# A change to a kernel

A Trainium2 kernel in Tile for eight cores. Each change is traced through the code before it is run; then its result is given, and at the end why.

## The inputs

From the reference program:

~~~python
kernel_name = 'mk_decoder_preln_d1_seqx_r4_de9f5f'
~~~

The reference program's inputs, by name, type and shape, before any split over the cores:

~~~text
x: bfloat16 [16, 128, 256]
ctx_512: bfloat16 [16, 128, 128]
L0_attn_Wq: bfloat16 [8, 16, 256, 64]
L0_attn_bq: bfloat16 [8, 16, 64]
L0_attn_Wk: bfloat16 [8, 16, 256, 64]
L0_attn_bk: bfloat16 [8, 16, 64]
L0_attn_Wv: bfloat16 [8, 16, 256, 64]
L0_attn_bv: bfloat16 [8, 16, 64]
L0_attn_Wo: bfloat16 [8, 1024, 256]
L0_attn_bo: bfloat16 [8, 256]
L0_attn_ln1_s: bfloat16 [8, 256]
L0_attn_ln1_b: bfloat16 [8, 256]
L0_attn_W1: bfloat16 [8, 256, 1024]
L0_attn_b1: bfloat16 [8, 1024]
L0_attn_W2: bfloat16 [8, 1024, 256]
L0_attn_b2: bfloat16 [8, 256]
L0_attn_ln2_s: bfloat16 [8, 256]
L0_attn_ln2_b: bfloat16 [8, 256]
L0_xattn_Wq: bfloat16 [256, 256]
L0_xattn_bq: bfloat16 [256]
L0_xattn_Wk: bfloat16 [128, 256]
L0_xattn_bk: bfloat16 [256]
L0_xattn_Wv: bfloat16 [128, 256]
L0_xattn_bv: bfloat16 [256]
L0_xattn_Wo: bfloat16 [256, 256]
L0_xattn_bo: bfloat16 [256]
L0_ffn_gate_w: bfloat16 [8, 256]
L0_ffn_shared_gate: bfloat16 [512, 256]
L0_ffn_shared_up: bfloat16 [512, 256]
L0_ffn_shared_down: bfloat16 [256, 512]
L0_ffn_r_gate: bfloat16 [8, 512, 256]
L0_ffn_r_up: bfloat16 [8, 512, 256]
L0_ffn_r_down: bfloat16 [8, 256, 512]
~~~

## The kernel

This version passes the check below. Parts that the changes do not touch are left out, as marked.

~~~python
from contextlib import ExitStack
import concourse.bass as bass
import concourse.tile as tile
from concourse import mybir
from concourse.masks import make_identity
from concourse.kernels.custom_comms.mesh import tile_mesh_allgather_device
A = mybir.AluOpType
AF = mybir.ActivationFunctionType
F32 = mybir.dt.float32
BF = mybir.dt.bfloat16
X = mybir.AxisListType.X
NL = 8
# ... lines 13 to 19 left out
def kernel(tc, ins, outs):
    nc = tc.nc
    ins = {k: v[:] for k, v in ins.items()}
    outs = [o[:] for o in outs]
    with (
        nc.allow_low_precision(reason="bf16 matmul operands"),
        tc.tile_pool(name="const", bufs=1) as cp,
        tc.tile_pool(name="wts", bufs=2) as wp,
        tc.tile_pool(name="act", bufs=2) as ap,
        tc.tile_pool(name="moe", bufs=1) as mp,
# ... lines 30 to 33 left out
def body(tc, nc, ins, outs, cp, wp, ap, mp, es):
    V, S, G, T, D = nc.vector, nc.scalar, nc.gpsimd, nc.tensor, nc.sync
    P = {}
    def pools(k):
        if k:
            es.pop_all().close()
        if k:
            P["acc"] = es.enter_context(tc.tile_pool(name="ps3", bufs=1, space=bass.MemoryType.PSUM))
        P["ps"] = es.enter_context(tc.tile_pool(name=f"ps{k}", bufs=5 if k else 6, space=bass.MemoryType.PSUM))
        P["ps2"] = es.enter_context(tc.tile_pool(name=f"psb{k}", bufs=2, space=bass.MemoryType.PSUM))
    pools(0)
    def big():
        return P["ps"].tile([128, 512], F32, name="big")
    def small(shape, dt=F32):
        return P["ps2"].tile(shape, dt, name="sm")
    def bigx(shape, dt=F32):
        return P["ps"].tile(shape, dt, name="big")
# ... lines 51 to 65 left out
    def load_w(l, w, part):
# ... lines 67 to 74 left out
        else:
            t = wp.tile([128, 2, 1024], BF, name="W1")
            D.dma_start(t[:], ins["L0_attn_W1"][l].rearrange("(t p) n -> p t n", p=128))
            w["W1"] = t
# ... lines 79 to 131 left out
    def tp(xh):
        pt = small([128, 2, 128], BF)
# ... lines 134 to 164 left out
    def pcols():
        pcol_ps = small([128, 128], BF)
# ... lines 167 to 193 left out
    x1, x2, X_ = {}, {}, {0: {}, 1: {}}
# ... lines 195 to 206 left out
    def pfK(c, b, l, w):
# ... lines 208 to 210 left out
    def pfQ(c, b, l, w):
        c["q"] = prefF(16 + l, brow)
    @op
    def pfW(c, b, l, w):
# ... lines 215 to 250 left out
    def sa(c, b, l, w):
        c["s"] = small([128, 16])
# ... lines 253 to 259 left out
    def sk(c, b, l, w):
        c["sk"] = ap.tile([128, 8], F32, name="sk")
        V.tensor_scalar_max(c["sk"][:], c["s"][:, 0:8], 1e-30)
    @op
    def lng(c, b, l, w):
        c["lng"] = ap.tile([128, 8], F32, name="lng")
        S.activation(c["lng"][:], c["sk"][:], AF.Ln, scale=1e6)
    @op
    def LG(c, b, l, w):
        S.preload_act_table_set(GELU)
    @op
    def LE(c, b, l, w):
# ... lines 272 to 282 left out
    def z2(c, b, l, w, j):
        c["z2", j] = ap.tile([128, 4, 128], F32, name="z2")
        G.tensor_tensor(c["z2", j][:], c["zs", j][:].rearrange("p (a t) -> p a t", a=4),
                        c["lng"][:, 4 * j:4 * j + 4].unsqueeze(2).broadcast_to([128, 4, 128]), A.add)
# ... lines 287 to 295 left out
    def rk(c, b, l, w):
        c["rk"] = ap.tile([128, 8], F32, name="rk")
        V.reciprocal(c["rk"][:], c["sk"][:])
    @op
    def c1(c, b, l, w):
        c["c1"] = ap.tile([128, 8], F32, name="c1")
        V.scalar_tensor_tensor(c["c1"][:], c["s"][:, 8:16], 0.5, c["rk"][:], A.mult, A.mult)
    @op
    def ch(c, b, l, w):
        c["ch"] = ap.tile([128, 8], F32, name="ch")
        V.tensor_add(c["ch"][:], c["c1"][:], bvh[:, l * 8:(l + 1) * 8])
    @op
    def cb(c, b, l, w):
        c["chb"] = ap.tile([128, 3], BF, name="chb")
        V.tensor_add(c["chb"][:], c["c1"][:, 5:8], bvh[:, l * 8 + 5:l * 8 + 8])
    @opj(range(8))
    def at(c, b, l, w, f):
# ... lines 313 to 315 left out
        if f < 4:
            G.tensor_scalar(o, i, 1.0, c["ch"][:, f:f + 1], A.add, A.mult)
        elif f == 4:
            V.scalar_tensor_tensor(o, i, 1.0, c["ch"][:, 4:5].broadcast_to([128, 128]), A.add, A.mult)
        else:
            S.activation(o, i, AF.Copy, scale=c["ch"][:, f:f + 1])
    @op
    def yob(c, b, l, w):
        c["yo"] = small([128, 256])
        c["nw"] = 0
        mm(c["yo"][:], sel(32 + l), brow2[:, 0:256], start=True, stop=False)
    @op
    def yo(c, b, l, w):
        for f in range(5, 8):
            mm(c["yo"][:], c["chb"][:, f - 5:f - 4].broadcast_to([128, 128]), w["Wo"][:, f, :], start=False, stop=False)
        c["nw"] += 1
    @opj(range(8))
    def w(c, b, l, w, f):
        c["nw"] += 1
        mm(c["yo"][:], c["att"][:, f, :], w["Wo"][:, f, :], start=False, stop=(c["nw"] == 9))
    @op
    def gx(c, b, l, w):
        c["gx"] = ap.tile([128, 256], F32, name="g", bufs=3)
        S.activation(c["gx"][:], c["yo"][:], AF.Gelu_apprx_tanh)
# ... lines 340 to 372 left out
    O["ex"] = lambda c, b, l, w: c.update(x2T=evac(c["pt"]))
    def ey(c, b, l, w):
        xT[b] = evac(c["pt"])
    O["ey"] = ey
    @opj((0, 1))
    def W_(c, b, l, w, j):
        mainF(c["hp"][j], w["W1"], c["x2T"], j)
    for j_ in (0, 1):
        O[f"W{j_}"] = O[f"W_{j_}"]
    def gh(j, i):
        def f(c, b, l, w):
            if "h" not in c:
                c["h"] = ap.tile([128, 8, 128], BF, name="hT")
            S.activation(c["h"][:, j * 4 + 2 * i:j * 4 + 2 * i + 2, :],
                         c["hp"][j][:].rearrange("p (a t) -> p a t", a=4)[:, 2 * i:2 * i + 2, :], AF.Gelu_apprx_tanh)
        return f
    def yh(j, i):
        def f(c, b, l, w):
            for q in (4 * j + 2 * i, 4 * j + 2 * i + 1):
                c["ny"] += 1
                mm(c["y"][:], c["h"][:, q, :], w["W2"][:, q, :], start=False, stop=(c["ny"] == 8))
        return f
    @op
    def yb(c, b, l, w):
        c["y"] = small([128, 256])
        c["ny"] = 0
        mm(c["y"][:], sel(40 + l), brow2[:, 0:256], start=True, stop=False)
    for j_ in range(2):
        for i_ in range(2):
            O[f"g{j_}{'ab'[i_]}"] = gh(j_, i_)
            O[f"y{j_}{'ab'[i_]}"] = yh(j_, i_)
    @op
    def gy(c, b, l, w):
        c["gy"] = ap.tile([128, 256], F32, name="g", bufs=3)
        S.activation(c["gy"][:], c["y"][:], AF.Gelu_apprx_tanh)
    @op
    def x1_(c, b, l, w):
        x1[b] = ap.tile([128, 256], F32, name="x1")
        V.scalar_tensor_tensor(x1[b][:], c["lt"][:], c["rs"][:], x0b[b][:], A.mult, A.add)
    def bs(c, b, l, w):
        bn(c, x1[b][:], 1e-5)
        ag(c)
    def ps(c, b, l, w):
        pw(c)
        X_[b]["st"] = (c["mv"], c["rs"])
    O["x1"], O["bs"], O["ps"] = O["x1"] if "x1" in O else x1_, bs, ps
    extras = {}
    def run_extra(n, slot):
        for f in extras.get((n, slot), ()):
            f()
    kblk, vaug, XW = {}, {}, {}
    pc2 = cp.tile([128, 128], F32, name="pc2")
    identf = cp.tile([128, 128], F32, name="identf")
    prio = cp.tile([128, 8], F32, name="prio")
    nms = [cp.tile([128, 128], BF, name=f"nm{b}") for b in range(2)]
    scps = [cp.tile([128, 128], BF, name=f"scp{b}") for b in range(2)]
    hmask = cp.tile([128, 8], F32, name="hmask")
    rows2 = cp.tile([128, 128], BF, name="rows2")
    x0b = {}
    def xdma():
        G.memset(rows2[:], 0.0)
        for i, n in enumerate(("bq", "bk", "bv")):
            D.dma_start(rows2[2 * i:2 * i + 2, :], ins["L0_xattn_" + n].rearrange("(r c) -> r c", c=128))
        for kt in range(2):
            D.dma_start(rows2[8 + 8 * kt:16 + 8 * kt, :], ins["L0_ffn_gate_w"][:, kt * 128:(kt + 1) * 128])
        for nm_, shp, src in (("ctx", [128, 2, 128], ins["ctx_512"].rearrange("b p d -> p b d")),
                              ("xwk", [128, 256], ins["L0_xattn_Wk"]),
                              ("xwv", [128, 256], ins["L0_xattn_Wv"]),
                              ("xwq", [128, 2, 256], ins["L0_xattn_Wq"].rearrange("(t p) n -> p t n", p=128)),
                              ("xwo", [128, 2, 256], ins["L0_xattn_Wo"].rearrange("(t p) n -> p t n", p=128))):
            t = cp.tile(shp, BF, name=nm_)
            D.dma_start(t[:], src)
            XW[nm_] = t
    def xmisc():
        hm1 = cp.tile([128, 8], F32, name="hm1")
        G.memset(hm1[:], 1.0)
        G.affine_select(out=hm1[:], in_=hm1[:], pattern=[[-16, 8]], compare_op=A.is_ge, fill=0.0, base=0, channel_multiplier=1)
        G.affine_select(out=hmask[:], in_=hm1[:], pattern=[[16, 8]], compare_op=A.is_ge, fill=0.0, base=15, channel_multiplier=-1)
        G.tensor_copy(identf[:], ident[:])
        for e in range(8):
            G.memset(prio[:, e:e + 1], float(8 - e))
        for b in range(2):
            G.memset(nms[b][:], 0.0)
            G.memset(scps[b][:], 0.0)
        p2 = bigx([128, 128], BF)
        T.transpose(p2[:], rows2[:], ident[:])
        V.tensor_copy(pc2[:], p2[:])
    cTs = {}
    def xctx(b):
        cps = bigx([128, 128], BF)
        T.transpose(cps[:], XW["ctx"][:, b, :], ident[:])
        cT = ap.tile([128, 128], BF, name="cT")
        V.tensor_copy(cT[:], cps[:])
        cTs[b] = cT
    def xk(b, t):
        kp = bigx([128, 128])
        mm(kp[:], XW["xwk"][:, t * 128:(t + 1) * 128], cTs[b][:], start=True, stop=True)
        kT = ap.tile([128, 128], F32, name="kT")
        V.tensor_scalar_add(kT[:], kp[:], pc2[:, 2 + t:3 + t])
        kb = cp.tile([128, 8, 128], BF, name=f"kblk{b}{t}")
        G.tensor_mul(kb[:], kT[:].unsqueeze(1).broadcast_to([128, 8, 128]), hmask[:].unsqueeze(2).broadcast_to([128, 8, 128]))
        kblk[b, t] = kb
    def xv(b):
        va = cp.tile([128, 16, 17], BF, name=f"vaug{b}")
        G.memset(va[:], 1.0)
        vp = bigx([128, 256])
        mm(vp[:], cTs[b][:], XW["xwv"][:], start=True, stop=True)
        V.tensor_copy(va[:, :, 0:16], vp[:].rearrange("p (h d) -> p h d", h=16))
        vaug[b] = va
    def mkx0b(b):
        t = ap.tile([128, 256], F32, name="x0b")
        G.tensor_add(t[:], W[NL - 1]["lnb"][:, 3, :], x0[:, b, :])
        x0b[b] = t
    EW = []
    def loadT(t, src, colsn):
        return [lambda kt=kt: D.dma_start_transpose(t[:, kt, :], src[:, kt * 128:(kt + 1) * 128]) for kt in range(colsn // 128)]
    hold = {}
    def expert_w(e):
        p = ("L0_ffn_shared_gate", "L0_ffn_shared_up", "L0_ffn_shared_down") if e == 0 else ("L0_ffn_r_gate", "L0_ffn_r_up", "L0_ffn_r_down")
        sg, su, sd = (ins[n] if e == 0 else ins[n][e - 1] for n in p)
        if e < 5:
            gu = mp.tile([128, 4, 512], BF, name=f"gu{e}")
            wd = mp.tile([128, 4, 256], BF, name=f"dd{e}")[:]
        else:
            gu = wp.tile([128, 4, 512], BF, name=("Wk", "Wq", "Wv", "Wo")[e - 5])
            if e % 2:
                hold["d"] = wp.tile([128, 8, 256], BF, name="W1" if e == 5 else "W2")
            wd = hold["d"][:, 0:4, :] if e % 2 else hold["d"][:, 4:8, :]
        wg, wu = gu[:, 0:2, :], gu[:, 2:4, :]
        EW.append((wg, wu, wd))
        return loadT(wg, sg, 256) + loadT(wu, su, 256) + loadT(wd, sd, 512)
    tq = []
    def early(k):
        def go():
            for _ in range(k):
                if not tq and len(EW) < 5:
                    tq.extend(expert_w(len(EW)))
                if tq:
                    tq.pop(0)()
        return go
    def late():
        for e in range(len(EW), 9):
            tq.extend(expert_w(e))
        while tq:
            tq.pop(0)()
    ex = extras
    ex[0, "dma"] = [xdma]
    for n in range(2, 14):
        ex[n, "dma"] = [early(4)]
    ex[14, "dma"] = [late]
    ex[2, "end"] = [xmisc]
    ex[3, "end"] = [lambda: xctx(0), lambda: xk(0, 0)]
    ex[4, "end"] = [lambda: xctx(1), lambda: xk(0, 1)]
    ex[5, "end"] = [lambda: xk(1, 0), lambda: xv(0)]
# ... lines 527 to 601 stand in the diff
            for k in range(3):
                load_w(n // 2 + 1, W[n // 2 + 1], k)
        run_extra(n, "dma")
    begin(0)
    for name in order:
        o, n = name.split(":")
        n = int(n)
        if name == "sa:0":
            pcols()
        O[o](C[n], n % 2, n // 2, W[n // 2])
        if o == "zx":
            run_extra(n, "end")
            if n + 1 < 2 * NL:
                begin(n + 1)
    pools(1)
    accs = P["acc"].tile([128, 2, 256], F32, name="acc")
    def warm(n):
        for _ in range(n):
            mm(accs[:].rearrange("p a d -> p (a d)"), ident[:], brow2[:, 0:512], start=True, stop=True)
    K = {}
    XS = {"A": X_[0], "B": X_[1]}
    def stats_v(z, eps):
        st = sts[eps].pop(0)
        sts[eps].append(st)
        V.bn_stats(st[:, 0:6], z)
        mv = ap.tile([128, 2], F32, name="mv", bufs=6)
        V.bn_aggr(mv[:], st[:])
        return mv
    def stats_p(mv):
        rs = ap.tile([128, 1], F32, name="rs", bufs=6)
        G.tensor_tensor(rs[:], mv[:, 1:2], mhalf[:], A.pow)
        return rs
    def sb(name, shape, dt=F32, **kw):
        return ap.tile(shape, dt, name=name, **kw)
    s, lw = XS["B"], W[NL - 1]
    lb = lw["lnb"]
    def bz():
        s["z"] = stt[1]["z"]
        s["mv"] = stats_v(s["z"][:], 1e-6)
    def bp():
        s["rs"] = stats_p(s["mv"])
    def bl():
        s["lt"] = ln_a(s["z"][:], s["mv"], 0, lb)
    def bx():
        s["xh"] = ln_b(s["lt"], s["rs"], 0, lb)
    def bt():
        s["pt"] = tp(s["xh"])
    def be():
        xT[1] = evac(s["pt"])
    def br():
        res[1] = resid(s["lt"], s["rs"], 0, lb)
    def bh():
        s["hp"] = prefF(24 + NL - 1, brow2)
    def bm(j):
        mainF(s["hp"][j], lw["W1"], xT[1], j)
    def bg(j):
        if j == 0:
            s["h"] = sb("hT", [128, 8, 128], BF)
        S.activation(s["h"][:, j * 4:(j + 1) * 4, :], s["hp"][j][:].rearrange("p (a t) -> p a t", a=4), AF.Gelu_apprx_tanh)
    def by(j):
        if j == 0:
            s["y2"] = small([128, 256])
            mm(s["y2"][:], sel(40 + NL - 1), brow2[:, 0:256], start=True, stop=False)
        for f in range(4 * j, 4 * j + 4):
            mm(s["y2"][:], s["h"][:, f, :], lw["W2"][:, f, :], start=False, stop=(f == 7))
    def gy():
        s["gy"] = sb("g", [128, 256], bufs=3)
        S.activation(s["gy"][:], s["y2"][:], AF.Gelu_apprx_tanh)
    def bz2():
        z = sb("z", [128, 256], bufs=4)
        V.tensor_add(z[:], s["gy"][:], res[1][:])
        s["z"] = z
    def bs2():
        s["mv"] = stats_v(s["z"][:], 1e-6)
    def bl2():
        s["lt"] = ln_a(s["z"][:], s["mv"], 2, lb)
    def bx1():
        t = sb("x1", [128, 256])
        V.scalar_tensor_tensor(t[:], s["lt"][:], s["rs"][:], x0b[1][:], A.mult, A.add)
        x1[1] = t
    def bst():
        s["mv"] = stats_v(x1[1][:], 1e-5)
    def bps():
        s["st"] = (s["mv"], stats_p(s["mv"]))
    K.update(bz=bz, bp=bp, bl=bl, bx=bx, bt=bt, be=be, br=br, bh=bh, bm0=lambda: bm(0), bm1=lambda: bm(1),
             bg0=lambda: bg(0), bg1=lambda: bg(1), by0=lambda: by(0), by1=lambda: by(1), gy=gy, bz2=bz2, bs2=bs2,
# ... lines 688 to 695 left out
    def batch(p, b):
# ... lines 697 to 703 left out
        def _():
            s["xh"] = xhat(x1[b][:], *s["st"])
# ... lines 706 to 712 left out
        def _():
            s["qp"] = small([128, 2, 128])
# ... lines 715 to 738 left out
        def _():
            s["np"] = small([128, 128], BF)
# ... lines 741 to 752 left out
        def ex(g):
            s["pT", g] = sb("pT", [128, 512], BF, bufs=4)
            S.activation(s["pT", g][:], s["s2", g][:], AF.Exp, scale=0.25)
        def av(g):
            if g == 0:
                s["av"] = small([128, 16, 17])
            for h in range(4):
                mm(s["av"][:, g * 4 + h, :], s["pT", g][:, h * 128:(h + 1) * 128], vaug[b][:, g * 4 + h, :], start=True, stop=True)
        for g in range(4):
            K[f"{p}s2{g}"] = lambda g=g: s2(g)
            K[f"{p}ex{g}"] = lambda g=g: ex(g)
# ... lines 764 to 773 left out
        def _():
            s["op"] = small([128, 2, 128], BF)
# ... lines 776 to 785 left out
        def _():
            s["yx"] = small([128, 256])
# ... lines 788 to 791 left out
        def _():
            x2[b] = sb("x2", [128, 256])
            V.tensor_add(x2[b][:], s["yx"][:], x1[b][:])
# ... lines 795 to 797 left out
        @put("p2")
# ... lines 799 to 805 left out
        def _():
            s["pf"] = small([128, 2, 128])
# ... lines 808 to 818 left out
        def _():
            s["lg"] = small([128, 8])
# ... lines 821 to 842 left out
        def _():
            s["sp"] = small([128, 128], BF)
            T.transpose(s["sp"][:], scps[b][:], ident[:])
        @put("sT")
        def _():
            s["scT"] = sb("scT", [128, 128], BF)
            V.tensor_copy(s["scT"][:], s["sp"][:])
            s["xes"] = [wp.tile([128, 4, 2, 128], BF, name=("W1", "W2")[b] if q else ("Wq", "Wk")[b]) for q in range(2)]
# ... lines 851 to 905 left out
    order = (
        "bz Axh bh w4 bl Atp w1 Aev Aq Aqa bp br bx bt be Asc10 "
        "bm0 bg0 Aqv Asc00 Amx10 Asc11 bm1 bg1 Amx11 Asc01 Amx00 by0 by1 gy EL Amx01 "
        "Ang Anp w1 Anm As21 Aex1 As20 As23 As22 Aex0 Aav0 Aav1 bz2 bs2 bp2 bl2 "
        "bx1 bst bps Aex3 Aav3 w1 Aex2 Aav2 w3 Ars Ao Aop Bxh Aoa Btp Aov "
        "Ay Bev Ax2 Ab2 Bq w1 Bqa Bsc10 w1 Bqv Bsc00 Bsc01 Bmx10 Ap2 Axn Bmx00 "
        "Apf Axf Axb Bmx01 Bsc11 w1 Bmx11 Alg Am Au0 Bng Ae2 Bnp w1 Bnm Bs21 "
# ... lines 913 to 927 left out
~~~

## The check

Each version is built for the chip and then run in the instruction-level simulator with its race detector on. The run must end, and the outputs must be finite and agree with the reference within bounds. A version can fail by a data race, a semaphore race, a deadlock, NaN or inf, wrong values, a read of memory that it has not written, or a refusal by the build. The simulator fills memory that was never written with NaN and refuses most reads of bytes that still belong to an earlier tile. Tile gives a tile its slot at its first write; tiles of one tag take their slots in the order in which the code first writes them, while other ready work may be reordered; a deadlock over slots is found when the kernel is built.

## Change 1, to the kernel above

~~~diff
--- before.py
+++ after.py
@@ -527,75 +527,75 @@
     ex[6, "end"] = [lambda: xk(1, 1), lambda: xv(1)]
     ex[14, "end"] = [lambda: mkx0b(0), lambda: mkx0b(1)]
     order = (
-        "pfK:0 pfQ:0 K0:0 e0:0 K1:0 ph0:0 e1:0 ph1:0 Q0:0 Q1:0 a0:0 a1:0 lq0:0 V0:0 lq1:0 sa:0 sb:0 pp0:0 sk:0 zs0:0 "
-        "V1:0 lng:0 LG:0 sp0:0 zs1:0 z20:0 pp1:0 z21:0 rk:0 th0:0 sp1:0 pfK:1 c1:0 ch:0 cb:0 yob:0 at0:0 yo:0 th1:0 at1:0 "
-        "at2:0 at5:0 at4:0 w1:0 w0:0 at3:0 at6:0 w2:0 w5:0 at7:0 w3:0 w6:0 w4:0 w7:0 pfQ:1 gx:0 K0:1 LE:1 zx:0 bx:0 "
-        "K1:1 agx:0 Q0:1 lx:0 px:0 e0:1 Q1:1 hx:0 qx:0 e1:1 V0:1 ph0:1 a0:1 tx:0 ph1:1 a1:1 sa:1 pp0:1 lq0:1 sb:1 "
-        "pfW:0 lq1:1 sk:1 ex:0 V1:1 zs0:1 lng:1 LG:1 sp0:1 W0:0 zs1:1 z20:1 W1:0 pp1:1 yb:0 rx:0 rk:1 g0a:0 sp1:1 g0b:0 "
-        "y0a:0 c1:1 g1a:0 z21:1 ch:1 y0b:0 cb:1 g1b:0 y1a:0 th0:1 y1b:0 pfK:2 gy:0 at0:1 th1:1 yob:1 zy:0 at1:1 yo:1 at2:1 "
-        "by:0 at5:1 w1:1 w0:1 at3:1 at6:1 w2:1 agy:0 at4:1 w5:1 at7:1 py:0 ly:0 w3:1 w6:1 w4:1 w7:1 hy:0 qy:0 gx:1 "
-        "ty:0 LE:2 zx:1 pfQ:2 ey:0 bx:1 K0:2 agx:1 lx:1 px:1 K1:2 e0:2 Q0:2 hx:1 qx:1 e1:2 ph0:2 Q1:2 a0:2 ry:0 "
-        "ph1:2 V0:2 a1:2 tx:1 lq0:2 sa:2 pp0:2 sb:2 pfW:1 lq1:2 sk:2 V1:2 ex:1 zs0:2 lng:2 LG:2 sp0:2 W0:1 zs1:2 z20:2 "
-        "W1:1 pp1:2 yb:1 g0a:1 rx:1 rk:2 sp1:2 g0b:1 y0a:1 g1a:1 c1:2 z21:2 y0b:1 ch:2 g1b:1 cb:2 y1a:1 th0:2 y1b:1 pfK:3 "
-        "gy:1 at0:2 th1:2 yob:2 zy:1 at1:2 yo:2 at2:2 by:1 at5:2 w1:2 w0:2 at3:2 at6:2 w2:2 agy:1 at4:2 w5:2 at7:2 py:1 "
-        "ly:1 w3:2 w6:2 w4:2 w7:2 hy:1 qy:1 gx:2 ty:1 LE:3 zx:2 pfQ:3 ey:1 bx:2 K0:3 agx:2 lx:2 px:2 K1:3 e0:3 "
-        "Q0:3 hx:2 qx:2 e1:3 ph0:3 Q1:3 a0:3 ry:1 ph1:3 V0:3 a1:3 tx:2 lq0:3 sa:3 pp0:3 sb:3 pfW:2 lq1:3 sk:3 V1:3 "
-        "ex:2 zs0:3 lng:3 LG:3 sp0:3 W0:2 zs1:3 z20:3 W1:2 pp1:3 yb:2 g0a:2 rx:2 rk:3 sp1:3 g0b:2 y0a:2 g1a:2 c1:3 z21:3 "
-        "y0b:2 ch:3 g1b:2 cb:3 y1a:2 th0:3 y1b:2 pfK:4 gy:2 at0:3 th1:3 yob:3 zy:2 at1:3 yo:3 at2:3 by:2 at5:3 w1:3 w0:3 "
-        "at3:3 at6:3 w2:3 agy:2 at4:3 w5:3 at7:3 py:2 ly:2 w3:3 w6:3 w4:3 w7:3 hy:2 qy:2 gx:3 ty:2 LE:4 zx:3 pfQ:4 "
-        "ey:2 bx:3 K0:4 agx:3 lx:3 px:3 K1:4 e0:4 Q0:4 hx:3 qx:3 e1:4 ph0:4 Q1:4 a0:4 ry:2 ph1:4 V0:4 a1:4 tx:3 "
-        "lq0:4 sa:4 pp0:4 sb:4 pfW:3 lq1:4 sk:4 V1:4 ex:3 zs0:4 lng:4 LG:4 sp0:4 W0:3 zs1:4 z20:4 W1:3 pp1:4 yb:3 g0a:3 "
-        "rx:3 rk:4 sp1:4 g0b:3 y0a:3 g1a:3 c1:4 z21:4 y0b:3 ch:4 g1b:3 cb:4 y1a:3 th0:4 y1b:3 pfK:5 gy:3 at0:4 th1:4 yob:4 "
-        "zy:3 at1:4 yo:4 at2:4 by:3 at5:4 w1:4 w0:4 at3:4 at6:4 w2:4 agy:3 at4:4 w5:4 at7:4 py:3 ly:3 w3:4 w6:4 w4:4 "
-        "w7:4 hy:3 qy:3 gx:4 ty:3 LE:5 zx:4 pfQ:5 ey:3 bx:4 K0:5 agx:4 lx:4 px:4 K1:5 e0:5 Q0:5 hx:4 qx:4 e1:5 "
-        "ph0:5 Q1:5 a0:5 ry:3 ph1:5 V0:5 a1:5 tx:4 lq0:5 sa:5 pp0:5 sb:5 pfW:4 lq1:5 sk:5 V1:5 ex:4 zs0:5 lng:5 LG:5 "
-        "sp0:5 W0:4 zs1:5 z20:5 W1:4 pp1:5 yb:4 g0a:4 rx:4 rk:5 sp1:5 g0b:4 y0a:4 g1a:4 c1:5 z21:5 y0b:4 ch:5 g1b:4 cb:5 "
-        "y1a:4 th0:5 y1b:4 pfK:6 gy:4 at0:5 th1:5 yob:5 zy:4 at1:5 yo:5 at2:5 by:4 at5:5 w1:5 w0:5 at3:5 at6:5 w2:5 agy:4 "
-        "at4:5 w5:5 at7:5 py:4 ly:4 w3:5 w6:5 w4:5 w7:5 hy:4 qy:4 gx:5 ty:4 LE:6 zx:5 pfQ:6 ey:4 bx:5 K0:6 agx:5 "
-        "lx:5 px:5 K1:6 e0:6 Q0:6 hx:5 qx:5 e1:6 ph0:6 Q1:6 a0:6 ry:4 ph1:6 V0:6 a1:6 tx:5 lq0:6 sa:6 pp0:6 sb:6 "
-        "pfW:5 lq1:6 sk:6 V1:6 ex:5 zs0:6 lng:6 LG:6 sp0:6 W0:5 zs1:6 z20:6 W1:5 pp1:6 yb:5 g0a:5 rx:5 rk:6 sp1:6 g0b:5 "
-        "y0a:5 g1a:5 c1:6 z21:6 y0b:5 ch:6 g1b:5 cb:6 y1a:5 th0:6 y1b:5 pfK:7 gy:5 at0:6 th1:6 yob:6 zy:5 at1:6 yo:6 at2:6 "
-        "by:5 at5:6 w1:6 w0:6 at3:6 at6:6 w2:6 agy:5 at4:6 w5:6 at7:6 py:5 ly:5 w3:6 w6:6 w4:6 w7:6 hy:5 qy:5 gx:6 "
-        "ty:5 LE:7 zx:6 pfQ:7 ey:5 bx:6 K0:7 agx:6 lx:6 px:6 K1:7 e0:7 Q0:7 hx:6 qx:6 e1:7 ph0:7 Q1:7 a0:7 ry:5 "
-        "ph1:7 V0:7 a1:7 tx:6 lq0:7 sa:7 pp0:7 sb:7 pfW:6 lq1:7 sk:7 V1:7 ex:6 zs0:7 lng:7 LG:7 sp0:7 W0:6 zs1:7 z20:7 "
-        "W1:6 pp1:7 yb:6 g0a:6 rx:6 rk:7 sp1:7 g0b:6 y0a:6 g1a:6 c1:7 z21:7 y0b:6 ch:7 g1b:6 cb:7 y1a:6 th0:7 y1b:6 pfK:8 "
-        "gy:6 at0:7 th1:7 yob:7 zy:6 at1:7 yo:7 at2:7 by:6 at5:7 w1:7 w0:7 at3:7 at6:7 w2:7 agy:6 at4:7 w5:7 at7:7 py:6 "
-        "ly:6 w3:7 w6:7 w4:7 w7:7 hy:6 qy:6 gx:7 ty:6 LE:8 zx:7 pfQ:8 ey:6 bx:7 K0:8 agx:7 lx:7 px:7 K1:8 e0:8 "
-        "Q0:8 hx:7 qx:7 e1:8 ph0:8 Q1:8 a0:8 ry:6 ph1:8 V0:8 a1:8 tx:7 lq0:8 sa:8 pp0:8 sb:8 pfW:7 lq1:8 sk:8 V1:8 "
-        "ex:7 zs0:8 lng:8 LG:8 sp0:8 W0:7 zs1:8 z20:8 W1:7 pp1:8 yb:7 g0a:7 rx:7 rk:8 sp1:8 g0b:7 y0a:7 g1a:7 c1:8 z21:8 "
-        "y0b:7 ch:8 g1b:7 cb:8 y1a:7 th0:8 y1b:7 pfK:9 gy:7 at0:8 th1:8 yob:8 zy:7 at1:8 yo:8 at2:8 by:7 at5:8 w1:8 w0:8 "
-        "at3:8 at6:8 w2:8 agy:7 at4:8 w5:8 at7:8 py:7 ly:7 w3:8 w6:8 w4:8 w7:8 hy:7 qy:7 gx:8 ty:7 LE:9 zx:8 pfQ:9 "
-        "ey:7 bx:8 K0:9 agx:8 lx:8 px:8 K1:9 e0:9 Q0:9 hx:8 qx:8 e1:9 ph0:9 Q1:9 a0:9 ry:7 ph1:9 V0:9 a1:9 tx:8 "
-        "lq0:9 sa:9 pp0:9 sb:9 pfW:8 lq1:9 sk:9 V1:9 ex:8 zs0:9 lng:9 LG:9 sp0:9 W0:8 zs1:9 z20:9 W1:8 pp1:9 yb:8 g0a:8 "
-        "rx:8 rk:9 sp1:9 g0b:8 y0a:8 g1a:8 c1:9 z21:9 y0b:8 ch:9 g1b:8 cb:9 y1a:8 th0:9 y1b:8 pfK:10 gy:8 at0:9 th1:9 yob:9 "
-        "zy:8 at1:9 yo:9 at2:9 by:8 at5:9 w1:9 w0:9 at3:9 at6:9 w2:9 agy:8 at4:9 w5:9 at7:9 py:8 ly:8 w3:9 w6:9 w4:9 "
-        "w7:9 hy:8 qy:8 gx:9 ty:8 LE:10 zx:9 pfQ:10 ey:8 bx:9 K0:10 agx:9 lx:9 px:9 K1:10 e0:10 Q0:10 hx:9 qx:9 e1:10 "
-        "ph0:10 Q1:10 a0:10 ry:8 ph1:10 V0:10 a1:10 tx:9 lq0:10 sa:10 pp0:10 sb:10 pfW:9 lq1:10 sk:10 V1:10 ex:9 zs0:10 lng:10 LG:10 "
-        "sp0:10 W0:9 zs1:10 z20:10 W1:9 pp1:10 yb:9 g0a:9 rx:9 rk:10 sp1:10 g0b:9 y0a:9 g1a:9 c1:10 z21:10 y0b:9 ch:10 g1b:9 cb:10 "
-        "y1a:9 th0:10 y1b:9 pfK:11 gy:9 at0:10 th1:10 yob:10 zy:9 at1:10 yo:10 at2:10 by:9 at5:10 w1:10 w0:10 at3:10 at6:10 w2:10 agy:9 "
-        "at4:10 w5:10 at7:10 py:9 ly:9 w3:10 w6:10 w4:10 w7:10 hy:9 qy:9 gx:10 ty:9 LE:11 zx:10 pfQ:11 ey:9 bx:10 K0:11 agx:10 "
-        "lx:10 px:10 K1:11 e0:11 Q0:11 hx:10 qx:10 e1:11 ph0:11 Q1:11 a0:11 ry:9 ph1:11 V0:11 a1:11 tx:10 lq0:11 sa:11 pp0:11 sb:11 "
-        "pfW:10 lq1:11 sk:11 V1:11 ex:10 zs0:11 lng:11 LG:11 sp0:11 W0:10 zs1:11 z20:11 W1:10 pp1:11 yb:10 g0a:10 rx:10 rk:11 sp1:11 g0b:10 "
-        "y0a:10 g1a:10 c1:11 z21:11 y0b:10 ch:11 g1b:10 cb:11 y1a:10 th0:11 y1b:10 pfK:12 gy:10 at0:11 th1:11 yob:11 zy:10 at1:11 yo:11 at2:11 "
-        "by:10 at5:11 w1:11 w0:11 at3:11 at6:11 w2:11 agy:10 at4:11 w5:11 at7:11 py:10 ly:10 w3:11 w6:11 w4:11 w7:11 hy:10 qy:10 gx:11 "
-        "ty:10 LE:12 zx:11 pfQ:12 ey:10 bx:11 K0:12 agx:11 lx:11 px:11 K1:12 e0:12 Q0:12 hx:11 qx:11 e1:12 ph0:12 Q1:12 a0:12 ry:10 "
-        "ph1:12 V0:12 a1:12 tx:11 lq0:12 sa:12 pp0:12 sb:12 pfW:11 lq1:12 sk:12 V1:12 ex:11 zs0:12 lng:12 LG:12 sp0:12 W0:11 zs1:12 z20:12 "
-        "W1:11 pp1:12 yb:11 g0a:11 rx:11 rk:12 sp1:12 g0b:11 y0a:11 g1a:11 c1:12 z21:12 y0b:11 ch:12 g1b:11 cb:12 y1a:11 th0:12 y1b:11 pfK:13 "
-        "gy:11 at0:12 th1:12 yob:12 zy:11 at1:12 yo:12 at2:12 by:11 at5:12 w1:12 w0:12 at3:12 at6:12 w2:12 agy:11 at4:12 w5:12 at7:12 py:11 "
-        "ly:11 w3:12 w6:12 w4:12 w7:12 hy:11 qy:11 gx:12 ty:11 LE:13 zx:12 pfQ:13 ey:11 bx:12 K0:13 agx:12 lx:12 px:12 K1:13 e0:13 "
-        "Q0:13 hx:12 qx:12 e1:13 ph0:13 Q1:13 a0:13 ry:11 ph1:13 V0:13 a1:13 tx:12 lq0:13 sa:13 pp0:13 sb:13 pfW:12 lq1:13 sk:13 V1:13 "
-        "ex:12 zs0:13 lng:13 LG:13 sp0:13 W0:12 zs1:13 z20:13 W1:12 pp1:13 yb:12 g0a:12 rx:12 rk:13 sp1:13 g0b:12 y0a:12 g1a:12 c1:13 z21:13 "
-        "y0b:12 ch:13 g1b:12 cb:13 y1a:12 th0:13 y1b:12 pfK:14 gy:12 at0:13 th1:13 yob:13 zy:12 at1:13 yo:13 at2:13 by:12 at5:13 w1:13 w0:13 "
-        "at3:13 at6:13 w2:13 agy:12 at4:13 w5:13 at7:13 py:12 ly:12 w3:13 w6:13 w4:13 w7:13 hy:12 qy:12 gx:13 ty:12 LE:14 zx:13 pfQ:14 "
-        "ey:12 bx:13 K0:14 agx:13 lx:13 px:13 K1:14 e0:14 Q0:14 hx:13 qx:13 e1:14 ph0:14 Q1:14 a0:14 ry:12 ph1:14 V0:14 a1:14 tx:13 "
-        "lq0:14 sa:14 pp0:14 sb:14 pfW:13 lq1:14 sk:14 V1:14 ex:13 zs0:14 lng:14 LG:14 sp0:14 W0:13 zs1:14 z20:14 W1:13 pp1:14 yb:13 g0a:13 "
-        "rx:13 rk:14 sp1:14 g0b:13 y0a:13 g1a:13 c1:14 z21:14 y0b:13 ch:14 g1b:13 cb:14 y1a:13 th0:14 y1b:13 pfK:15 gy:13 at0:14 th1:14 yob:14 "
-        "zy:13 at1:14 yo:14 at2:14 by:13 at5:14 w1:14 w0:14 at3:14 at6:14 w2:14 agy:13 at4:14 w5:14 at7:14 py:13 ly:13 w3:14 w6:14 w4:14 "
-        "w7:14 hy:13 qy:13 gx:14 ty:13 LE:15 zx:14 pfQ:15 ey:13 bx:14 K0:15 agx:14 lx:14 px:14 K1:15 e0:15 Q0:15 hx:14 qx:14 e1:15 "
-        "ph0:15 Q1:15 a0:15 ry:13 ph1:15 V0:15 a1:15 tx:14 lq0:15 sa:15 pp0:15 sb:15 pfW:14 lq1:15 sk:15 V1:15 ex:14 zs0:15 lng:15 LG:15 "
-        "sp0:15 W0:14 zs1:15 z20:15 W1:14 pp1:15 yb:14 g0a:14 rx:14 rk:15 sp1:15 g0b:14 y0a:14 g1a:14 c1:15 z21:15 y0b:14 ch:15 g1b:14 cb:15 "
-        "y1a:14 th0:15 y1b:14 yob:15 yo:15 gy:14 at0:15 th1:15 zy:14 at1:15 at2:15 by:14 at5:15 w1:15 w0:15 at3:15 at6:15 w2:15 agy:14 at4:15 "
-        "w5:15 at7:15 py:14 ly:14 w3:15 w6:15 w4:15 w7:15 x1:14 gx:15 bs:14 zx:15 ps:14 "
+        "pfK:0 pfQ:0 K0:0 e0:0 K1:0 ph0:0 e1:0 ph1:0 Q0:0 Q1:0 a0:0 sa:0 sb:0 a1:0 sk:0 lq0:0 V0:0 lq1:0 zs0:0 lng:0 "
+        "LG:0 pp0:0 z20:0 V1:0 zs1:0 sp0:0 pp1:0 th0:0 z21:0 rk:0 sp1:0 pfK:1 c1:0 ch:0 th1:0 cb:0 yob:0 at3:0 pfQ:1 at2:0 "
+        "at7:0 at4:0 yo:0 at0:0 at5:0 w2:0 at1:0 at6:0 w7:0 w0:0 w3:0 w4:0 w5:0 w6:0 w1:0 pfW:0 gx:0 K0:1 LE:1 zx:0 "
+        "K1:1 bx:0 agx:0 Q0:1 e0:1 lx:0 px:0 Q1:1 e1:1 qx:0 ph0:1 a0:1 hx:0 V0:1 a1:1 rx:0 ph1:1 lq0:1 tx:0 sa:1 "
+        "ex:0 lq1:1 sb:1 V1:1 sk:1 pp0:1 lng:1 yb:0 W0:0 LG:1 zs0:1 W1:0 pp1:1 z20:1 sp0:1 g0a:0 zs1:1 g0b:0 sp1:1 g1b:0 "
+        "y0a:0 g1a:0 y0b:0 rk:1 z21:1 th0:1 y1b:0 c1:1 ch:1 y1a:0 cb:1 pfK:2 gy:0 at3:1 yob:1 th1:1 zy:0 pfQ:2 at2:1 by:0 "
+        "at0:1 yo:1 at7:1 at1:1 at5:1 agy:0 w2:1 at4:1 w7:1 py:0 at6:1 ly:0 w0:1 w3:1 w4:1 w5:1 w6:1 qy:0 hy:0 w1:1 "
+        "gx:1 ty:0 pfW:1 LE:2 ey:0 ry:0 zx:1 K0:2 bx:1 K1:2 e0:2 agx:1 lx:1 px:1 Q0:2 e1:2 ph0:2 qx:1 Q1:2 a0:2 "
+        "hx:1 V0:2 a1:2 ph1:2 rx:1 tx:1 lq0:2 sa:2 ex:1 sb:2 V1:2 lq1:2 sk:2 pp0:2 yb:1 lng:2 W0:1 LG:2 zs0:2 W1:1 "
+        "pp1:2 z20:2 sp0:2 g0a:1 zs1:2 g0b:1 sp1:2 y0a:1 g1b:1 y0b:1 rk:2 g1a:1 z21:2 y1b:1 c1:2 th0:2 ch:2 y1a:1 cb:2 pfK:3 "
+        "gy:1 at3:2 yob:2 th1:2 zy:1 pfQ:3 at2:2 at0:2 by:1 yo:2 at7:2 at1:2 at5:2 agy:1 w2:2 at4:2 w7:2 py:1 at6:2 ly:1 "
+        "w0:2 w3:2 w4:2 w5:2 w6:2 qy:1 hy:1 w1:2 gx:2 ty:1 pfW:2 LE:3 ey:1 ry:1 zx:2 K0:3 bx:2 K1:3 e0:3 agx:2 "
+        "lx:2 px:2 Q0:3 e1:3 ph0:3 qx:2 Q1:3 a0:3 hx:2 V0:3 a1:3 ph1:3 rx:2 tx:2 lq0:3 sa:3 ex:2 sb:3 V1:3 lq1:3 "
+        "sk:3 pp0:3 yb:2 lng:3 W0:2 LG:3 zs0:3 W1:2 pp1:3 z20:3 sp0:3 g0a:2 zs1:3 g0b:2 sp1:3 y0a:2 g1b:2 y0b:2 rk:3 g1a:2 "
+        "z21:3 y1b:2 c1:3 th0:3 ch:3 y1a:2 cb:3 pfK:4 gy:2 at3:3 yob:3 th1:3 zy:2 pfQ:4 at2:3 at0:3 by:2 yo:3 at7:3 at1:3 "
+        "at5:3 agy:2 w2:3 at4:3 w7:3 py:2 at6:3 ly:2 w0:3 w3:3 w4:3 w5:3 w6:3 qy:2 hy:2 w1:3 gx:3 ty:2 pfW:3 LE:4 "
+        "ey:2 ry:2 zx:3 K0:4 bx:3 K1:4 e0:4 agx:3 lx:3 px:3 Q0:4 e1:4 ph0:4 qx:3 Q1:4 a0:4 hx:3 V0:4 a1:4 ph1:4 "
+        "rx:3 tx:3 lq0:4 sa:4 ex:3 sb:4 V1:4 lq1:4 sk:4 pp0:4 yb:3 lng:4 W0:3 LG:4 zs0:4 W1:3 pp1:4 z20:4 sp0:4 g0a:3 "
+        "zs1:4 g0b:3 sp1:4 y0a:3 g1b:3 y0b:3 rk:4 g1a:3 z21:4 y1b:3 c1:4 th0:4 ch:4 y1a:3 cb:4 pfK:5 gy:3 at3:4 yob:4 th1:4 "
+        "zy:3 pfQ:5 at2:4 at0:4 by:3 yo:4 at7:4 at1:4 at5:4 agy:3 w2:4 at4:4 w7:4 py:3 at6:4 ly:3 w0:4 w3:4 w4:4 w5:4 "
+        "w6:4 qy:3 hy:3 w1:4 gx:4 ty:3 pfW:4 LE:5 ey:3 ry:3 zx:4 K0:5 bx:4 K1:5 e0:5 agx:4 lx:4 px:4 Q0:5 e1:5 "
+        "ph0:5 qx:4 Q1:5 a0:5 hx:4 V0:5 a1:5 ph1:5 rx:4 tx:4 lq0:5 sa:5 ex:4 sb:5 V1:5 lq1:5 sk:5 pp0:5 yb:4 lng:5 "
+        "W0:4 LG:5 zs0:5 W1:4 pp1:5 z20:5 sp0:5 g0a:4 zs1:5 g0b:4 sp1:5 y0a:4 g1b:4 y0b:4 rk:5 g1a:4 z21:5 y1b:4 c1:5 th0:5 "
+        "ch:5 y1a:4 cb:5 pfK:6 gy:4 at3:5 yob:5 th1:5 zy:4 pfQ:6 at2:5 at0:5 by:4 yo:5 at7:5 at1:5 at5:5 agy:4 w2:5 at4:5 "
+        "w7:5 py:4 at6:5 ly:4 w0:5 w3:5 w4:5 w5:5 w6:5 qy:4 hy:4 w1:5 gx:5 ty:4 pfW:5 LE:6 ey:4 ry:4 zx:5 K0:6 "
+        "bx:5 K1:6 e0:6 agx:5 lx:5 px:5 Q0:6 e1:6 ph0:6 qx:5 Q1:6 a0:6 hx:5 V0:6 a1:6 ph1:6 rx:5 tx:5 lq0:6 sa:6 "
+        "ex:5 sb:6 V1:6 lq1:6 sk:6 pp0:6 yb:5 lng:6 W0:5 LG:6 zs0:6 W1:5 pp1:6 z20:6 sp0:6 g0a:5 zs1:6 g0b:5 sp1:6 y0a:5 "
+        "g1b:5 y0b:5 rk:6 g1a:5 z21:6 y1b:5 c1:6 th0:6 ch:6 y1a:5 cb:6 pfK:7 gy:5 at3:6 yob:6 th1:6 zy:5 pfQ:7 at2:6 at0:6 "
+        "by:5 yo:6 at7:6 at1:6 at5:6 agy:5 w2:6 at4:6 w7:6 py:5 at6:6 ly:5 w0:6 w3:6 w4:6 w5:6 w6:6 qy:5 hy:5 w1:6 "
+        "gx:6 ty:5 pfW:6 LE:7 ey:5 ry:5 zx:6 K0:7 bx:6 K1:7 e0:7 agx:6 lx:6 px:6 Q0:7 e1:7 ph0:7 qx:6 Q1:7 a0:7 "
+        "hx:6 V0:7 a1:7 ph1:7 rx:6 tx:6 lq0:7 sa:7 ex:6 sb:7 V1:7 lq1:7 sk:7 pp0:7 yb:6 lng:7 W0:6 LG:7 zs0:7 W1:6 "
+        "pp1:7 z20:7 sp0:7 g0a:6 zs1:7 g0b:6 sp1:7 y0a:6 g1b:6 y0b:6 rk:7 g1a:6 z21:7 y1b:6 c1:7 th0:7 ch:7 y1a:6 cb:7 pfK:8 "
+        "gy:6 at3:7 yob:7 th1:7 zy:6 pfQ:8 at2:7 at0:7 by:6 yo:7 at7:7 at1:7 at5:7 agy:6 w2:7 at4:7 w7:7 py:6 at6:7 ly:6 "
+        "w0:7 w3:7 w4:7 w5:7 w6:7 qy:6 hy:6 w1:7 gx:7 ty:6 pfW:7 LE:8 ey:6 ry:6 zx:7 K0:8 bx:7 K1:8 e0:8 agx:7 "
+        "lx:7 px:7 Q0:8 e1:8 ph0:8 qx:7 Q1:8 a0:8 hx:7 V0:8 a1:8 ph1:8 rx:7 tx:7 lq0:8 sa:8 ex:7 sb:8 V1:8 lq1:8 "
+        "sk:8 pp0:8 yb:7 lng:8 W0:7 LG:8 zs0:8 W1:7 pp1:8 z20:8 sp0:8 g0a:7 zs1:8 g0b:7 sp1:8 y0a:7 g1b:7 y0b:7 rk:8 g1a:7 "
+        "z21:8 y1b:7 c1:8 th0:8 ch:8 y1a:7 cb:8 pfK:9 gy:7 at3:8 yob:8 th1:8 zy:7 pfQ:9 at2:8 at0:8 by:7 yo:8 at7:8 at1:8 "
+        "at5:8 agy:7 w2:8 at4:8 w7:8 py:7 at6:8 ly:7 w0:8 w3:8 w4:8 w5:8 w6:8 qy:7 hy:7 w1:8 gx:8 ty:7 pfW:8 LE:9 "
+        "ey:7 ry:7 zx:8 K0:9 bx:8 K1:9 e0:9 agx:8 lx:8 px:8 Q0:9 e1:9 ph0:9 qx:8 Q1:9 a0:9 hx:8 V0:9 a1:9 ph1:9 "
+        "rx:8 tx:8 lq0:9 sa:9 ex:8 sb:9 V1:9 lq1:9 sk:9 pp0:9 yb:8 lng:9 W0:8 LG:9 zs0:9 W1:8 pp1:9 z20:9 sp0:9 g0a:8 "
+        "zs1:9 g0b:8 sp1:9 y0a:8 g1b:8 y0b:8 rk:9 g1a:8 z21:9 y1b:8 c1:9 th0:9 ch:9 y1a:8 cb:9 pfK:10 gy:8 at3:9 yob:9 th1:9 "
+        "zy:8 pfQ:10 at2:9 at0:9 by:8 yo:9 at7:9 at1:9 at5:9 agy:8 w2:9 at4:9 w7:9 py:8 at6:9 ly:8 w0:9 w3:9 w4:9 w5:9 "
+        "w6:9 qy:8 hy:8 w1:9 gx:9 ty:8 pfW:9 LE:10 ey:8 ry:8 zx:9 K0:10 bx:9 K1:10 e0:10 agx:9 lx:9 px:9 Q0:10 e1:10 "
+        "ph0:10 qx:9 Q1:10 a0:10 hx:9 V0:10 a1:10 ph1:10 rx:9 tx:9 lq0:10 sa:10 ex:9 sb:10 V1:10 lq1:10 sk:10 pp0:10 yb:9 lng:10 "
+        "W0:9 LG:10 zs0:10 W1:9 pp1:10 z20:10 sp0:10 g0a:9 zs1:10 g0b:9 sp1:10 y0a:9 g1b:9 y0b:9 rk:10 g1a:9 z21:10 y1b:9 c1:10 th0:10 "
+        "ch:10 y1a:9 cb:10 pfK:11 gy:9 at3:10 yob:10 th1:10 zy:9 pfQ:11 at2:10 at0:10 by:9 yo:10 at7:10 at1:10 at5:10 agy:9 w2:10 at4:10 "
+        "w7:10 py:9 at6:10 ly:9 w0:10 w3:10 w4:10 w5:10 w6:10 qy:9 hy:9 w1:10 gx:10 ty:9 pfW:10 LE:11 ey:9 ry:9 zx:10 K0:11 "
+        "bx:10 K1:11 e0:11 agx:10 lx:10 px:10 Q0:11 e1:11 ph0:11 qx:10 Q1:11 a0:11 hx:10 V0:11 a1:11 ph1:11 rx:10 tx:10 lq0:11 sa:11 "
+        "ex:10 sb:11 V1:11 lq1:11 sk:11 pp0:11 yb:10 lng:11 W0:10 LG:11 zs0:11 W1:10 pp1:11 z20:11 sp0:11 g0a:10 zs1:11 g0b:10 sp1:11 y0a:10 "
+        "g1b:10 y0b:10 rk:11 g1a:10 z21:11 y1b:10 c1:11 th0:11 ch:11 y1a:10 cb:11 pfK:12 gy:10 at3:11 yob:11 th1:11 zy:10 pfQ:12 at2:11 at0:11 "
+        "by:10 yo:11 at7:11 at1:11 at5:11 agy:10 w2:11 at4:11 w7:11 py:10 at6:11 ly:10 w0:11 w3:11 w4:11 w5:11 w6:11 qy:10 hy:10 w1:11 "
+        "gx:11 ty:10 pfW:11 LE:12 ey:10 ry:10 zx:11 K0:12 bx:11 K1:12 e0:12 agx:11 lx:11 px:11 Q0:12 e1:12 ph0:12 qx:11 Q1:12 a0:12 "
+        "hx:11 V0:12 a1:12 ph1:12 rx:11 tx:11 lq0:12 sa:12 ex:11 sb:12 V1:12 lq1:12 sk:12 pp0:12 yb:11 lng:12 W0:11 LG:12 zs0:12 W1:11 "
+        "pp1:12 z20:12 sp0:12 g0a:11 zs1:12 g0b:11 sp1:12 y0a:11 g1b:11 y0b:11 rk:12 g1a:11 z21:12 y1b:11 c1:12 th0:12 ch:12 y1a:11 cb:12 pfK:13 "
+        "gy:11 at3:12 yob:12 th1:12 zy:11 pfQ:13 at2:12 at0:12 by:11 yo:12 at7:12 at1:12 at5:12 agy:11 w2:12 at4:12 w7:12 py:11 at6:12 ly:11 "
+        "w0:12 w3:12 w4:12 w5:12 w6:12 qy:11 hy:11 w1:12 gx:12 ty:11 pfW:12 LE:13 ey:11 ry:11 zx:12 K0:13 bx:12 K1:13 e0:13 agx:12 "
+        "lx:12 px:12 Q0:13 e1:13 ph0:13 qx:12 Q1:13 a0:13 hx:12 V0:13 a1:13 ph1:13 rx:12 tx:12 lq0:13 sa:13 ex:12 sb:13 V1:13 lq1:13 "
+        "sk:13 pp0:13 yb:12 lng:13 W0:12 LG:13 zs0:13 W1:12 pp1:13 z20:13 sp0:13 g0a:12 zs1:13 g0b:12 sp1:13 y0a:12 g1b:12 y0b:12 rk:13 g1a:12 "
+        "z21:13 y1b:12 c1:13 th0:13 ch:13 y1a:12 cb:13 pfK:14 gy:12 at3:13 yob:13 th1:13 zy:12 pfQ:14 at2:13 at0:13 by:12 yo:13 at7:13 at1:13 "
+        "at5:13 agy:12 w2:13 at4:13 w7:13 py:12 at6:13 ly:12 w0:13 w3:13 w4:13 w5:13 w6:13 qy:12 hy:12 w1:13 gx:13 ty:12 pfW:13 LE:14 "
+        "ey:12 ry:12 zx:13 K0:14 bx:13 K1:14 e0:14 agx:13 lx:13 px:13 Q0:14 e1:14 ph0:14 qx:13 Q1:14 a0:14 hx:13 V0:14 a1:14 ph1:14 "
+        "rx:13 tx:13 lq0:14 sa:14 ex:13 sb:14 V1:14 lq1:14 sk:14 pp0:14 yb:13 lng:14 W0:13 LG:14 zs0:14 W1:13 pp1:14 z20:14 sp0:14 g0a:13 "
+        "zs1:14 g0b:13 sp1:14 y0a:13 g1b:13 y0b:13 rk:14 g1a:13 z21:14 y1b:13 c1:14 th0:14 ch:14 y1a:13 cb:14 pfK:15 gy:13 at3:14 yob:14 th1:14 "
+        "zy:13 pfQ:15 at2:14 at0:14 by:13 yo:14 at7:14 at1:14 at5:14 agy:13 w2:14 at4:14 w7:14 py:13 at6:14 ly:13 w0:14 w3:14 w4:14 w5:14 "
+        "w6:14 qy:13 hy:13 w1:14 gx:14 ty:13 pfW:14 LE:15 ey:13 ry:13 zx:14 K0:15 bx:14 K1:15 e0:15 agx:14 lx:14 px:14 Q0:15 e1:15 "
+        "ph0:15 qx:14 Q1:15 a0:15 hx:14 V0:15 a1:15 ph1:15 rx:14 tx:14 lq0:15 sa:15 ex:14 sb:15 V1:15 lq1:15 sk:15 pp0:15 yb:14 lng:15 "
+        "W0:14 LG:15 zs0:15 W1:14 pp1:15 z20:15 sp0:15 g0a:14 zs1:15 g0b:14 sp1:15 y0a:14 g1b:14 y0b:14 rk:15 g1a:14 z21:15 y1b:14 c1:15 th0:15 "
+        "ch:15 y1a:14 cb:15 yob:15 yo:15 gy:14 at3:15 th1:15 zy:14 at2:15 at0:15 by:14 at7:15 w2:15 at1:15 at5:15 agy:14 at4:15 w7:15 py:14 "
+        "at6:15 w0:15 ly:14 w3:15 w4:15 w5:15 w6:15 x1:14 w1:15 gx:15 bs:14 zx:15 ps:14 "
     ).split()
     def begin(n):
         if n % 2 == 0 and n // 2 + 1 < NL:
~~~

### Trace

1. The diff has one hunk. It rewrites the `order` string, the sequence of `op:n` calls for the 16 cells. No tile shape, tag, `bufs` or operand changes. What moves: `pfQ:n+1` and `pfW:n` now stand before `zx:n`. `sa:0 sb:0` stand before `a1:0`. The `at`/`w` ops start with `at3` and `w2`. `g1b` stands before `g1a`, `qx`/`qy` before `hx`/`hy`, `a1` before `ph1`, `rx` before `tx`, and `ry:n` before `zx:n+1`. Touched: PSUM tags "big" (6 slots) and "sm" (2 slots), and the `ap` tags.

2. Accumulation into `c["yo"]`. `yob` sets `nw = 0` and issues `start=True`; `yo` adds 1 and each `w` adds 1, with `stop=(c["nw"] == 9)`. Cell 0: `yob:0`, `yo:0`, then w2 w7 w0 w3 w4 w5 w6 w1. That is 9 increments, so `w1` carries the stop. Cell 15 has `cb:15 yob:15 yo:15`, then w2 w7 w0 w3 w4 w5 w6 w1, also 9. Each `w` follows its own `at`: in cell 2, at3 at2 at0 at7 at1 at5 stand before w2, at4 before w7, and at6 before w0. Each group is complete and opens first.

3. Accumulation into `c["y"]`. `yb:1` precedes `y0a:1 y0b:1 y1b:1 y1a:1`, each adding 2, so `ny == 8` falls on the second matmul of `y1a`. `g1b:1` precedes `y1b:1`, and `g1a:1` precedes `y1a:1`. Does `g1b` before `g1a` break the creation of `hT`? `if "h" not in c` creates it in whichever comes first, here `g0a`.

4. Operands of `at`. `ch:2` precedes `at3:2`. `at3:2` stands before `th1:2` but after `th0:2`, and block 3 belongs to half 0 (`4 * j`). `at7:2` comes after `th1:2`. The three lines that make `c["att"]` are left out, so whether they key on f = 0 cannot be read. The visible sibling `gh` uses a not-in-c guard.

5. "sm" slots, steady trip. First writes run `tx:1`, `sa:2`, `yb:1`, `yob:2`, `ty:1`, `tx:2`. `yb:1` needs the slot of `tx:1`, read by `ex:1`, which is earlier. `yob:2` needs that of `sa:2`, last read by `c1:2`, earlier. `ty:1` needs `yb:1`, read by `gy:1`, earlier. `tx:2` needs `yob:2`, read by `gx:2`, earlier. `sa:3` needs `ty:1`, read by `ey:1`, earlier. Start: pcols, `sa:0`, `yob:0`, `tx:0` (after `c1:0`), `sa:1` (after `gx:0`), `yb:0` (after `ex:0`). End: `yob:15` follows `c1:15`. Two slots suffice throughout.

6. "big" slots, steady trip. The bodies of `prefF`, K, e, ph, Q and V are mostly left out; `c["hp"][j]` shows two tiles per prefill. Before `zx:2` the code has written K3 (2), Q3 (2) and W2 (2): all six slots. `V0:3` comes after `ph0:3`, which by its place ends K3's first tile; `V1:3` comes after `ph1:3`. `pfK:4` comes after `pp0:3`, `pp1:3`, `zs1:3` and `g1a:2`, when those tiles are finished.

7. Extras at `zx`. `ex[2, "end"] = [xmisc]` runs at `zx:2` and writes `p2 = bigx(...)` with all six slots taken. In the old order `pfQ:3` and `pfW:2` were still to come. Is this a deadlock? `p2` waits for the release of one tile, say K3's first, which follows `K0:3 e0:3 ph0:3`. Those come later in code, but they write into an already held bank and SBUF, and make no first write of tag "big". Their inputs come from `ey:1` and layer 1 weights, neither behind `p2`. Only same-tag first writes are held in order, so that ready work may pass the blocked transpose. Then `V.tensor_copy(pc2[:], p2[:])` frees `p2`. No cycle forms.

8. Extras of cells 3 to 6. At `zx:3`, `cps` then `kp` need slots while K4, Q4 and W3 are held. One release from `K0:4 e0:4 ph0:4` serves `cps`, whose slot frees after the copy to `cT`; `kp` then follows and frees after `tensor_scalar_add`. `xv` is the same: `vp` is read at once. K0:4 reads `xT[0]` from `ey:2`, before `zx:3`, and never `kblk` or `vaug`. The result is waiting time only.

9. `sa:0 sb:0` before `a1:0`. The visible algebra is z = zs + ln(1e6·sk) and c1 = s[8:16]·0.5/sk, so columns 0:8 are the key sums and need `ph0`/`ph1`, both earlier. Columns 8:16 are read by `c1:0`, after `sp1:0`. `a1` sits on the Q side and feeds `lq1:0`, which is later. The bodies are left out; nothing printed ties `sa` to `a1`. `pcols()` still runs at `sa:0`, and every op ahead of it was already ahead of it in the old order.

10. `a1:2` before `ph1:2`: if the two shared a two-slot tag with `e1`, `a1` would wait for `ph1`, which does not need `a1`. Free of a cycle.

11. `qx` before `hx`. Both bodies are left out. `lx` and `px` precede both, and both precede `tx`. Whether one creates what the other fills cannot be read, and no verdict is put on it.

12. Residuals. `ry:1` now writes `res[1]` before `zx:2`, which is for b = 0; `zx:1` and `zy:1`, the earlier readers of `res[1]`, stand before it, and `zx:3` reads the new one. `ry:0` uses the result that `qy:0` makes from the `lt` of `ly:0`, before `lx:1`. `ry:13` precedes `zx:15`.

13. ACT tables: `LG:n` follows `lng:n` and precedes the gelus; `LE:n+1` follows `gx:n` and precedes `e0:n+1`. The Trainium skill's ScalarE page says the compiler back end puts a load before every activation that needs one, so a changed order costs time at most.

14. End: `x1:14` follows `ly:14` and `py:14`, and `x0b[0]` is made at `zx:14`. `bs:14` and `ps:14` fill `X_[0]["st"]` before `pools(1)`. `late` at `begin(14)` loads into slots of layer 6 weights, whose remaining readers in cell 13 do not wait for the experts.

15. No fault is established. The riskiest new access is the first write of `p2` into a full "big" pool; `V.tensor_copy(pc2[:], p2[:])` and the independence of `K0:3 e0:3 ph0:3` close it. What remains are the unseen bodies of `at`, `hx` and `qx`. The forecast is a pass.

Verdict before the run: it passes the check (chance of passing: 83 in 100).

### Result

The version deadlocked.

~~~text
concourse.bass_interp.DeadlockException: Deadlock detected!
Tile big_869 (needed by I-870, InstMatmult from kernel.py::458) is waiting for a slot of tag 'big' (without tag= or offset=, a tile's tag is its name) of pool 'ps0' (bufs=6); all of that tag's slots are held by big_777, big_779, big_791, big_796, big_835, big_840.
Tile Wk_1093 (needed by I-1094, InstDMACopy from kernel.py::63) is waiting for a slot of tag 'Wk' (without tag= or offset=, a tile's tag is its name) of pool 'wts' (bufs=2); all of that tag's slots are held by Wk_223, Wk_619.
If the tiles on a line above must be live at the same time, raise bufs= for their tag or give some of them another tag.
Core 0, ins I-871, InstTensorCopy from kernel.py::459 deadlocked waiting for instruction I-870, InstMatmult from kernel.py::458 to complete in instruction I-871
Core 0, ins I-876, InstMatmult from kernel.py::221 deadlocked waiting for instruction I-870, InstMatmult from kernel.py::458 to start in instruction I-876
Core 0, ins I-877, InstMatmult from kernel.py::221 deadlocked waiting for instruction I-876, InstMatmult from kernel.py::221 to start in instruction I-877
Core 0, ins I-878, InstBNStats from kernel.py::343 deadlocked waiting for instruction I-871, InstTensorCopy from kernel.py::459 to start in instruction I-878
Core 0, ins I-879, InstMatmult from kernel.py::221 deadlocked waiting for instruction I-877, InstMatmult from kernel.py::221 to start in instruction I-879
Core 0, ins I-882, InstActivation from kernel.py::225 deadlocked waiting for instruction I-877, InstMatmult from kernel.py::221 to complete in instruction I-882
Core 0, ins I-884, InstBNStatsAggregate from kernel.py::347 deadlocked waiting for instruction I-878, InstBNStats from kernel.py::343 to complete in instruction I-884
Core 0, ins I-886, InstTensorScalarPtr from kernel.py::143 deadlocked waiting for instruction I-884, InstBNStatsAggregate from kernel.py::347 to complete in instruction I-886
[cut]
~~~

## Trying a fix

`big_869`, needed by I-870, is likely `p2` of `xmisc`, run at `zx:2`. Its six blockers recount as K3 (777, 779), Q3 (791, 796) and W2 (835, 840), two likely from each of `pfK:3`, `pfQ:3` and `pfW:2`. Step 7 saw the full pool but let later K3 work pass. I-876, likely `K0:3`, instead waits for I-870 to start, and K3's tiles are free only after such work: a cycle. `Wk_1093` likely waits behind it. The list is cut. The change set it off by moving `pfQ:n+1` and `pfW:n` before `zx:n`. The extras need a free bank. Running them after `gx:n`, before `pfW:n`, leaves two free and keeps the new order. It also mends cells 3 to 6, whose extras meet the same full pool.

~~~diff
--- before.py
+++ after.py
@@ -610,6 +610,7 @@
             pcols()
         O[o](C[n], n % 2, n // 2, W[n // 2])
+        if o == "gx":
+            run_extra(n, "end")
         if o == "zx":
-            run_extra(n, "end")
             if n + 1 < 2 * NL:
                 begin(n + 1)
~~~

After `gx:n` only K and Q of cell n+1 hold "big", four of six; V of cell n and W of n-1 were read earlier. Each extra is evacuated by VectorE from its own inputs, and at most two tiles are needed together, before `pfW:n` takes two. `mkx0b` still precedes `x1:14`, with layer 7's `lnb` loaded. The remaining risk is a second fault in the long reordered string that the first one hid, such as in the unseen `hx` and `qx`. Chance of passing: 85 in 100.

The patched version passed the check.

The run confirms that the cycle is gone and that cells 3 to 6 complete under the check; the patched version was not run on a chip. The patch cures the fault and keeps the new `order`. It gives up placement: a tile of `pfW:n` may wait until an extra's bank is copied out. `mkx0b` moved too, without need of a bank. That `big_869` is `p2` can be counted: the hunk starts at line 527, and counting back from there puts `T.transpose(p2[:], rows2[:], ident[:])` on line 458. The tile counts per prefill and the body of `K0:3` were guesses at left-out lines.

## Why change 1 failed

The rule that decides is order on one engine. A transpose is a MATMUL, and the Trainium skill's TensorE page says that MATMULs start and complete in program order. Where TensorE's order is fixed, as I-876 waiting for I-870 to start shows here, a first write that waits for a slot must not stand ahead, in that order, of the matmuls whose results let that slot go.

Before the change, `LE:3 zx:2 pfQ:3` and the later `pfW:2` left only the pair of `pfK:3` held at `zx:2`, so the extras found free banks.

On a chip. The build stops while the instructions are being ordered, so no program exists and nothing reaches a chip.

The trace in hindsight. Step 7 went wrong. It counted correctly: six tiles held, and `p2` in need of another. It then closed the question with "ready work may pass the blocked transpose", assuming that `K0:3` could overtake it. The string `zx:2 K0:3 bx:2 K1:3 e0:3`, with `run_extra(n, "end")` right after the `zx` op, put the transpose first. The message shows no such overtaking: I-876 waits for I-870 to start.

Step 8 repeats the assumption for `cps`, `kp` and `vp`; "The result is waiting time only" is unsupported. By the code those later extras met the same full tag, though the failing run shows no block there. Step 15 inherits the error by naming `K0:3 e0:3 ph0:3` as what closes the risk. The unseen bodies of `at`, `hx` and `qx`, its other doubt, showed no fault in the patched version, which keeps their new order.

To carry over. When a reorder lets other tiles take every slot of a tag before a helper first writes a tile of that tag, check whether the instructions that free a slot stand behind, or depend on work that stands behind, that first write in its engine's order. Where that order is fixed, do not count on the scheduler to lift them past it.
